# A change to a kernel

A Trainium2 kernel in raw Bass. Each change is traced through the code before it is run; then its result is given, and at the end why.

## The inputs

From the reference program:

~~~python
kernel_name = 'mk_recurrent_d1_jaxref_r8_98e8c6'
~~~

The reference program's inputs, by name, type and shape:

~~~text
L0_attn_hidden_states: float32 [8, 512, 128]
L0_attn_in_proj_w: float32 [512, 128]
L0_attn_conv_w: float32 [256, 32, 4]
L0_attn_conv_b: float32 [256]
L0_attn_ln_g: float32 [256]
L0_attn_ln_b: float32 [256]
L0_attn_fc_w: float32 [128, 256]
L0_attn_fc_b: float32 [128]
L0_attn_cproj_w: float32 [256, 128]
L0_attn_cproj_b: float32 [256]
L0_attn_out_w: float32 [128, 256]
L0_ffn_ln1_w: float32 [128]
L0_ffn_ln1_b: float32 [128]
L0_ffn_w_qkv: float32 [128, 384]
L0_ffn_w_proj: float32 [128, 128]
L0_ffn_ln2_w: float32 [128]
L0_ffn_ln2_b: float32 [128]
L0_ffn_gate_w: float32 [128, 8]
L0_ffn_gate_b: float32 [8]
L0_ffn_w1: float32 [8, 128, 512]
L0_ffn_w2: float32 [8, 512, 128]
~~~

## The kernel

This version passes the check below. Parts that the changes do not touch are left out, as marked.

~~~python
from contextlib import ExitStack
import numpy as np
import concourse.bass as bass
from concourse import mybir
F32 = mybir.dt.float32
FR = mybir.dt.float32r
BF16 = mybir.dt.bfloat16
I32 = mybir.dt.int32
U32 = mybir.dt.uint32
ALU = mybir.AluOpType
ACT = mybir.ActivationFunctionType
AX = mybir.AxisListType
P = 128
EPS = 1e-5
NB, L, D = 8, 512, 128
NT = L // P
CI = 256
NC = CI // P
TAPS = 4
H = 16
DK = D // H
HG = 4
NG = H // HG
PADL = TAPS - 1
NE = 8
HID = 512
NHC = HID // P
SCALE = float(DK) ** -0.5
ROW = 4 * D + 1
SEG = NB * L + 2 * P
TILE = 2 * P
N_TILES = NB * L // TILE + NE
# ... lines 33 to 39 stand in the diff
     ln1_w, ln1_b, w_qkv, w_proj, ln2_w, ln2_b, gate_w, gate_b, w_exp,
     ident_in, ones_pattern, expert_rank, segment_start, token_no, before, tile_no, tile_edges) = ins
    x_v = x.rearrange("b (t p) d -> b p t d", p=P)
# ... lines 43 to 46 left out
    with ExitStack() as ctx:
# ... lines 48 to 51 left out
        ps = ctx.enter_context(nc.psum_tensor("ps", [P, 8, 512], F32))
        prob = sb("prob", [P, 2 * HG, NT, L])
        blk_sb = prob[:, 7, 0:2, :].rearrange("p a n -> p (a n)").rearrange("p (j c n) -> p j c n", j=TAPS, c=NC)
# ... lines 55 to 57 left out
        ident = sb("ident", [P, P])
# ... lines 59 to 68 left out
        wqkv_sb = sb("wqkv_sb", [P, 3 * D])
        wproj_sb = sb("wproj_sb", [P, D])
        ln2w_sb = sb("ln2w_sb", [P, 1])
        ln2b_sb = sb("ln2b_sb", [P, 1])
        gw_sb = sb("gw_sb", [P, NE])
# ... lines 74 to 81 left out
        before_bf = sb("before_bf", [P, P], BF16)
        ones_bf = sb("ones_bf", [P, P], BF16)
        ones = sb("ones", [P, P])
# ... lines 85 to 91 left out
        s_bias = sb("s_bias", [P, 1])
# ... lines 93 to 102 left out
        xn1T = sb("xn1T", [P, L])
        qk_hl = sb("qk_hl", [P, 4, L], FR)
        q_st = sb("q_st", [P, NG, L], FR)
        k_one = sb("k_one", [P, H, L], FR)
        v_sb = sb("v_sb", [P, NT, H, 32])
# ... lines 108 to 116 left out
        h_rs = sb("h_rs", [P, NT])
        diag = sb("diag", [P, NT, P])
        rbc = sb("rbc", [P, L])
        zr = sb("zr", [P, L])
        zb = sb("zb", [P, L])
        tz = sb("tz", [P, L])
        s1 = sb("s1", [P, L])
        sT = sb("sT", [P, L])
        mx = sb("mx", [P, NG, NT, HG])
# ... lines 126 to 133 left out
        xn2 = row[:, :, 0:D]
        x2 = row[:, :, D:2 * D]
        s_tok = row[:, :, 2 * D:3 * D]
# ... lines 137 to 143 left out
        x3T = sb("x3T", [P, L])
        lg = sb("lg", [P, NT, NE])
# ... lines 146 to 149 left out
        hot = sb("hot", [P, NT, NE], BF16)
# ... lines 151 to 154 left out
        slot = sb("slot", [P, NT], U32)
# ... lines 156 to 205 left out
        S = {n: sem(n) for n in names}
# ... lines 207 to 209 left out
        stacked = [sem(f"stacked{half}") for half in range(2)]
        c_placed = [sem(f"c_placed{g}") for g in range(NG)]
        weights = [(ident[:], ident_in), (w_h_sb, w_h), (w_gT_sb[:], w_gT), (blk_sb, conv_blk), (cb_sb[:], conv_b),
                   (lng_sb[:], ln_g), (lnb_sb[:], ln_b), (fcT_sb[:], fcT), (fcb_sb[:], fc_b), (cproj_sb, cproj),
                   (cpb_sb[:], cproj_b), (outT_sb[:], outT), (ln1w_sb[:], ln1_w), (ln1b_sb[:], ln1_b), (wqkv_sb[:], w_qkv),
                   (wproj_sb[:], w_proj), (ln2w_sb[:], ln2_w), (ln2b_sb[:], ln2_b), (gw_sb[:], gate_w), (gb_sb[:], gate_b),
# ... lines 216 to 220 left out
        def expert_tiles(eng, step):
            for r in range(BUFS):
                step(r, r, True, False)
            with eng.Fori(1, PASSES - 1) as n:
                for r in range(BUFS):
                    step(n * BUFS + r, r, False, False)
            for r in range(BUFS):
# ... lines 228 to 233 stand in the diff
            with eng.Fori(2, NB - 1) as b:
                body(b, False, False, False)
            body(NB - 1, False, False, True)
        with nc.Block() as block:
            @block.sync
            def _(sp):
# ... lines 240 to 245 left out
                def spill_qk(b, first):
                    sp.wait_ge(S["qk_split"], 2 * b + 2)
                    sp.dma_start(qk_dram, qk_hl[:].bitcast(F32)).then_inc(S["qk_spilled"], 16)
                def stack_qk(b, first, half):
# ... lines 250 to 252 left out
                    else:
                        part(sp)
                        sp.wait_ge(S["e_done"], H * NT * (b - 1) + H * NT // 2 * (half + 1))
                    groups = slice(half * NG // 2, (half + 1) * NG // 2)
                    for copy, (q_piece, k_piece) in enumerate(((0, 2), (1, 2), (0, 3))):
                        rows = slice(32 * copy, 32 * copy + 32)
                        src = qk_dram[:, q_piece, :].rearrange("(g r) n -> r g n", g=NG)[:, groups, :]
                        sp.dma_start(q_st[rows, groups, :].bitcast(F32), src).then_inc(stacked[half], 16)
                        for j in range(HG):
# ... lines 262 to 264 left out
                            sp.dma_start(dst.bitcast(F32), src).then_inc(stacked[half], 16)
# ... lines 266 to 268 left out
                def body(b, first, second, last):
# ... lines 270 to 272 left out
                    if not first:
                        sp.wait_ge(S["scattered"], 64 * b)
                    sp.dma_start(x_row, x_v[b]).then_inc(S["xrow_loaded"], 16)
                    for g in range(NG):
                        sp.wait_ge(S["crow_ready"], NG * b + g + 1)
                        sp.dma_start(q_st[C_ROW:C_ROW + 2 * HG, g, :].bitcast(F32),
                                     crow[:].bitcast(F32)).then_inc(c_placed[g], 16)
                    if not last:
                        for half in range(2):
                            sp.wait_ge(stacked[half], 240 * b + 240)
# ... lines 283 to 285 left out
                sp.wait_ge(S["scattered"], 64 * NB)
                sp.wait_ge(S["tiles_ready"], 3)
                sp.wait_ge(S["pad_set"], 2)
                for e in range(NE):
                    at = sp.value_load(pad_row[0:1, e:e + 1], min_val=0, max_val=NE * SEG - TILE)
# ... lines 291 to 307 left out
            def _(pe):
                mm = nc.tensor.matmul
                tr = nc.tensor.transpose
                pe.wait_ge(S["wts_loaded"], 16 * len(weights))
                pe.wait_ge(S["setup_dve"], 3)
# ... lines 313 to 322 left out
                for c in range(NC):
                    mm(ps[:, 4, 0:1], outT_sb[:, c, :], cpb_sb[:, c:c + 1], start=(c == 0), stop=(c == NC - 1))
                for c in range(NC):
                    last = mm(ps[:, 5, 0:D], cproj_sb[:, c, :], outT_sb[:, c, :], start=(c == 0), stop=(c == NC - 1))
                last.then_inc(S["setup_pe"], 1)
                def p_transpose(b):
                    pe.wait_ge(S["xn_ready"], b + 1)
                    for t in range(NT):
                        last = tr(ps[:, 0, t * P:(t + 1) * P], xn[:, t, :], ident[:])
                    last.then_inc(S["xT_done"], 1)
                    for t in range(NT):
                        last = tr(ps[:, 1, t * P:(t + 1) * P], xn1[:, t, :], ident[:])
                    last.then_inc(S["xT_done"], 1)
                def p_qk(b):
                    pe.wait_ge(S["xn1T_ready"], b + 1)
# ... lines 338 to 358 stand in the diff
                    pe.wait_ge(S["sq_ready"], 2 * b + 2)
                    for c in range(NC):
                        mm(ps[0:32, 4, :], ones[:, 0:32], hm[:, c, :], start=(c == 0), stop=(c == NC - 1),
                           skip_group_check=True)
                        last = mm(ps[32:64, 4, :], ones[:, 0:32], sq[:, c, :], start=(c == 0), stop=(c == NC - 1),
                                  skip_group_check=True)
                    last.then_inc(S["sums_done"], 1)
                def a_stat_transpose(b):
                    pe.wait_ge(S["srow_ready"], b + 1)
                    part(pe)
                    for t in range(NT):
                        last = tr(ps[:, 5, t * 64:(t + 1) * 64], srow[:, t * P:(t + 1) * P], ident[0:64, 0:64])
                    last.then_inc(S["statT_done"], 1)
                def a_z(b):
                    for c in range(NC):
                        last = mm(ps[:, 6, :], fcc[:, c, :], hm[:, c, :], start=(c == 0), stop=(c == NC - 1))
# ... lines 375 to 381 stand in the diff
                        mm(ps[:, 7, :], outT_sb[:, c, :], hm[:, c, :], start=(c == 0), stop=False)
                    pe.wait_ge(S["s1_ready"], b + 1)
                    mm(ps[:, 7, :], w_so[:], s1[:], start=False, stop=True).then_inc(S["sT_done"], 1)
                def a_s_transpose(b):
                    pe.wait_ge(S["sT_ready"], b + 1)
                    pe.wait_ge(S["zr_ready"], b + 1)
# ... lines 388 to 403 stand in the diff
                    for t in range(NT):
                        last = tr(ps[0:2 * HG, 7, t * P:(t + 1) * P], negc[:, g, t, :].bitcast(F32), ident[:])
                    last.then_inc(S["cT_done"], 1)
                def e_step(b, first, g, k):
                    n = g * HG * NT + k
                    if not (first and n < 2):
                        pe.wait_ge(S["exp_done"], H * NT * b + n - 1)
                    mt = k % NT
                    mm(ps[:, 4 + n % 2, :], k_one[:, g * HG + k // NT, mt * P:(mt + 1) * P], q_st[:, g, :],
                       start=True, stop=True).then_inc(S["e_done"], 1)
                def pv(b, g, mt):
                    if mt == 0:
                        pe.wait_ge(S["exp_done"], H * NT * b + HG * NT * (g + 1))
# ... lines 417 to 424 left out
                def y_transpose(b, g):
# ... lines 426 to 428 left out
                    for t in range(NT):
                        last = tr(ps[:, 7, t * P:(t + 1) * P], yraw[:, t * P:(t + 1) * P], ident[:])
                    last.then_inc(S["yT_done"], 1)
                def f_y(b):
                    pe.wait_ge(S["ynorm_ready"], NG * b + NG)
                    for t in range(NT):
                        last = tr(ps[:, 2, t * P:(t + 1) * P], ytok[:, t].rearrange("p g j d -> p (g j d)"), ident[:])
                    last.then_inc(S["ytT_done"], 1)
                def f_proj(b):
                    pe.wait_ge(S["yTs_ready"], b + 1)
                    for t in range(NT):
                        last = mm(ps[:, 3, t * D:(t + 1) * D], yTs[:, t * P:(t + 1) * P], wproj_sb[:], start=True,
                                  stop=True, skip_group_check=True)
                    last.then_inc(S["proj_done"], 1)
# ... lines 443 to 468 stand in the diff
                pe.wait_ge(S["setup_act"], 2)
                p_transpose(0)
# ... lines 471 to 549 stand in the diff
                                    pe.wait_ge(S["crow_ready"], NG * b + NG)
                                y_transpose(b, g - 2)
                    for mt in range(NT):
# ... lines 553 to 558 left out
                f_xn2(NB - 1)
# ... lines 560 to 603 left out
                pe.wait_ge(S["base_ready"], NB + 1)
# ... lines 605 to 608 left out
            def _(act):
                A = nc.scalar.activation
                act.preload_act_table(ACT.Exp)
                act.wait_ge(S["setup_pe"], 1)
                A(wc[:].rearrange("p j c -> p (j c)"), ps[:, 0:2, :].rearrange("p k n -> p (k n)"), ACT.Copy,
                  scale=0.5).then_inc(S["setup_act"], 1)
                act.wait_ge(S["setup_pe"], 3)
                A(w_so[:], ps[:, 5, 0:D], ACT.Copy, scale=0.5).then_inc(S["setup_act"], 1)
                def p_xT(b, first):
                    act.wait_ge(S["xT_done"], 2 * b + 1)
                    if not first:
                        act.wait_ge(S["conv_done"], 2 * b)
                    A(xnT[:, PADL:PADL + L], ps[:, 0, :], ACT.Copy).then_inc(S["xnT_ready"], 1)
# ... lines 622 to 624 left out
                    A(xn1T[:], ps[:, 1, :], ACT.Identity, bias=ln1b_sb[:], scale=ln1w_sb[:]).then_inc(S["xn1T_ready"], 1)
                def p_v(b, first):
                    act.wait_ge(S["v_done"], b + 1)
                    if first:
                        act.wait_ge(S["ones_set"], 6)
# ... lines 630 to 636 stand in the diff
                p_v(0, True)
                def exp_step(b, first, g, k):
                    n = g * HG * NT + k
                    act.wait_ge(S["e_done"], H * NT * b + n + 1)
# ... lines 641 to 645 left out
                    A(prob[:, (g % 2) * HG + k // NT, k % NT, :], ps[:, 4 + n % 2, :], ACT.Exp,
                      scale=SCALE).then_inc(S["exp_done"], 1)
                def y_copy(b, g, first):
                    act.wait_ge(S["pv_done"], NG * b + g + 1)
# ... lines 650 to 655 stand in the diff
                        act.wait_ge(S["proj_done"], b)
                    A(yTs[:], ps[:, 2, :], ACT.Copy).then_inc(S["yTs_ready"], 1)
                def f_x3T(b, first):
# ... lines 659 to 665 stand in the diff
                        if not first:
                            act.wait_ge(S["u_ready"], 2 * b)
                        A(th[:, c, :], ps[:, 4 + c, :], ACT.Tanh, scale=0.5).then_inc(S["tanh_ready"], 1)
# ... lines 669 to 671 left out
                    for c in range(NC):
# ... lines 673 to 675 left out
                        A(sq[:, c, :], hm[:, c, :], ACT.Square).then_inc(S["sq_ready"], 1)
# ... lines 677 to 679 left out
                    A(srow[:], ps[0:64, 4, :], ACT.Copy).then_inc(S["srow_ready"], 1)
                    if not first:
                        f_x3T(b - 1, second)
# ... lines 683 to 705 stand in the diff
                                p_xT(b + 1, False)
                    y_copy(b, NG - 1, first)
                batches(act, body)
# ... lines 709 to 711 left out
                def x3_scale(i, r, start):
# ... lines 713 to 715 left out
                    A(x3s[r % 2], ps[:, r % 2, 0:TILE], ACT.Identity, bias=ln2b_sb[:], scale=ln2w_sb[:])\
                        .then_inc(S["x3s_ready"], 1)
                def gelu(i, r, start):
                    for half in range(2):
                        act.wait_ge(S["hid_done"], 2 * i + half + 1)
# ... lines 721 to 724 left out
                def y_out(i, r, start):
# ... lines 726 to 728 left out
                    A(yTe, ps[:, 4 + r % 2, 0:TILE], ACT.Copy).then_inc(S["yTe_ready"], 1)
                def tanh_half(i, r, start):
# ... lines 731 to 733 left out
                    A(te, fe, ACT.Tanh, scale=0.5).then_inc(S["te_ready"], 1)
# ... lines 735 to 745 left out
            def _(pool):
                G = nc.gpsimd
                def p_norm(b, first):
# ... lines 749 to 754 left out
                    G.tensor_tensor(x_rs[:], x_ve[:], neg_half[:], ALU.pow).then_inc(S["xp_chain"], 1)
                    pool.wait_ge(S["xp_chain"], chain + 1)
                    G.tensor_tensor(x_tmp[:, 0, :], x_mv[:, :, 1], x_rs[:], ALU.mult).then_inc(S["xp_chain"], 1)
                    pool.wait_ge(S["xp_chain"], chain + 2)
                    G.tensor_tensor(x_tmp[:, 1, :], x_tmp[:, 0, :], x_rs[:], ALU.mult).then_inc(S["xp_chain"], 1)
                    pool.wait_ge(S["xp_chain"], chain + 3)
                    part(pool)
                    G.tensor_scalar(x_tmp[:, 2, :], x_tmp[:, 1, :], EPS, None, ALU.add).then_inc(S["xp_chain"], 1)
                    pool.wait_ge(S["xp_chain"], chain + 4)
                    G.tensor_tensor(x_r1[:], x_tmp[:, 2, :], neg_half[:], ALU.pow).then_inc(S["x_r1"], 1)
                    for t in range(NT):
                        G.tensor_scalar(xn[:, t, :], x_tok[:, t, :], x_mv[:, t, 0:1], x_rs[:, t:t + 1],
                                        ALU.subtract, ALU.mult).then_inc(S["xn_part"], 1)
# ... lines 768 to 773 left out
                def scatter_rows(b):
                    pool.wait_ge(S["slot_ready"], b + 1)
                    pool.wait_ge(S["stok_ready"], b + 1)
# ... lines 777 to 780 left out
                    for t in range(NT):
                        G.indirect_dma_start(rows_dram, bass.IndirectOffsetOnAxis(slot[:, t:t + 1], 0), row[:, t, :],
                                             None, bounds_check=NE * SEG - 1, oob_is_err=False)\
                            .then_inc(S["scattered"], 16)
                pool.wait_ge(S["ones_set"], 8)
                p_norm(0, True)
                def f_norm(b, first):
# ... lines 788 to 791 left out
                    G.tensor_tensor(f_rs[:], f_ve[:], neg_half[:], ALU.pow).then_inc(S["f_rs_ready"], 1)
                    if not first:
                        pool.wait_ge(S["scattered"], 64 * b)
# ... lines 795 to 801 left out
                def number_rows(b):
                    G.tensor_scalar(no_row, no_now[:], 1.0, None, ALU.mult).then_inc(S["norow_ready"], 1)
                    pool.wait_ge(S["norow_ready"], b + 1)
                    part(pool)
                    G.tensor_scalar(no_now[:], no_now[:], float(L), None, ALU.add).then_inc(S["no_next"], 1)
                def body(b, first, second, last):
# ... lines 808 to 813 left out
                    G.tensor_scalar(xres[:].rearrange("p t d -> p (t d)"), xn[:].rearrange("p t d -> p (t d)"), 1.0,
                                    None, ALU.mult).then_inc(S["xres_ready"], 1)
                    if not first:
                        number_rows(b - 1)
                    pool.wait_ge(S["h_var_ready"], b + 1)
# ... lines 819 to 824 stand in the diff
                    if not first:
                        pool.wait_ge(S["s1_ready"], b)
                        part(pool)
                    G.tensor_scalar(zb[:], zr[:], fc_bias[:, 0:1], None, ALU.add).then_inc(S["zb_ready"], 1)
                    if not last:
                        p_norm(b + 1, False)
                G.tensor_scalar(no_now[:], tok_sb[:], 1.0, None, ALU.mult).then_inc(S["no_next"], 1)
# ... lines 832 to 835 left out
                G.memset(pad.rearrange("p h r -> p (h r)"), 0.0).then_inc(S["pad_set"], 1)
                pool.wait_ge(S["pad_set"], 1)
                G.memset(pad[:, :, 4 * D:4 * D + 1], NO_TOKEN).then_inc(S["pad_set"], 1)
                def weigh_store(i, r, start, end):
# ... lines 840 to 842 left out
                    G.tensor_tensor(sg, rt[r][:, :, 2 * D:3 * D], ge, ALU.mult).then_inc(S["sg_ready"], 1)
# ... lines 844 to 854 left out
            def _(dve):
                V = nc.vector
                V.memset(ones[:], 1.0).then_inc(S["ones_set"], 1)
                V.memset(neg_half[:], -0.5).then_inc(S["ones_set"], 1)
                V.memset(mean_w[:], 1.0 / CI).then_inc(S["setup_dve"], 1)
                V.memset(xnT[:, 0:PADL], 0.0).then_inc(S["setup_dve"], 1)
                V.memset(v_sb[:].rearrange("p t h d -> p (t h d)"), 0.0).then_inc(S["ones_set"], 1)
                dve.wait_ge(S["wts_loaded"], 16 * len(weights))
                dve.wait_ge(S["ones_set"], 3)
                V.memset(v_sb[:, :, :, DK:DK + 1], 1.0).then_inc(S["ones_set"], 1)
                V.tensor_tensor(fcg, fcT_sb[:], lng_sb[:].rearrange("p (c o) -> p c o", o=1).to_broadcast([P, NC, D]),
                                ALU.mult).then_inc(S["setup_dve"], 1)
# ... lines 867 to 873 left out
                V.tensor_copy(q_st[:], zero).then_inc(S["ones_set"], 1)
                V.tensor_copy(before_bf[:], before_sb[:])
                V.tensor_copy(ones_bf[:], ones[:]).then_inc(S["ones_set"], 1)
                V.tensor_copy(base[:], seg_sb[:]).then_inc(S["base_ready"], 1)
                V.memset(zeros8[:], 0.0).then_inc(S["ones_set"], 1)
                V.tensor_scalar(half_cb[:], cb_sb[:], 0.5, None, ALU.mult).then_inc(S["setup_dve"], 1)
# ... lines 880 to 893 left out
                def p_split(b, first):
                    for i in range(2):
# ... lines 896 to 900 left out
                        V.tensor_tensor(qk_hl[:, 2 * i + 1, :], ps[:, 2 + i, :], qk_hl[:, 2 * i, :].bitcast(F32),
                                        ALU.subtract).then_inc(S["qk_split"], 1)
                p_stats(0, True)
                dve.wait_ge(S["setup_pe"], 3)
                V.tensor_tensor(fcc[:], fcg, ps[:, 2, 0:D].rearrange("p (o d) -> p o d", o=1).to_broadcast([P, NC, D]),
                                ALU.subtract).then_inc(S["setup_dve"], 1)
                V.tensor_tensor(fc_bias[:], ps[:, 3, 0:1], fcb_sb[:], ALU.add).then_inc(S["setup_dve"], 1)
                V.tensor_copy(s_bias[:], ps[:, 4, 0:1]).then_inc(S["setup_dve"], 1)
                V.tensor_scalar(h_mean[:], ones[:, 0:NT], 0.0, None, ALU.mult).then_inc(S["setup_dve"], 1)
                dve.wait_ge(S["setup_dve"], 8)
                p_split(0, True)
                def reduce_max(b, first, n):
                    head, pair = n // 2, n % 2
                    g, j = head // HG, head % HG
# ... lines 915 to 921 stand in the diff
                    if not first:
                        dve.wait_ge(S["cT_done"], NG * b)
                    V.tensor_scalar(negc[:, g, :, 0:HG], mx[:, g, :, :], -1.0, None, ALU.mult).then_inc(S["negh_ready"], 1)
                    dve.wait_ge(S["negh_ready"], NG * b + g + 1)
                    V.scalar_tensor_tensor(negc[:, g, :, HG:2 * HG], mx[:, g, :, :], -1.0,
                                           negc[:, g, :, 0:HG].bitcast(F32), ALU.mult, ALU.subtract)\
                        .then_inc(S["negc_ready"], 1)
                def c_row(b, first, g):
                    dve.wait_ge(S["cT_done"], NG * b + g + 1)
                    if g > 0:
                        dve.wait_ge(c_placed[g - 1], 16 * b + 16)
                    elif not first:
                        dve.wait_ge(c_placed[NG - 1], 16 * b)
                    V.tensor_copy(crow[:], ps[0:2 * HG, 7, :]).then_inc(S["crow_ready"], 1)
                def y_norm(b, first, g):
# ... lines 937 to 942 left out
                    V.reciprocal(rden[:], yv[:, :, :, DK]).then_inc(S["rden_ready"], 1)
                    dve.wait_ge(S["rden_ready"], NG * b + g + 1)
                    V.tensor_tensor(ytok[:, :, g, :, :], yv[:, :, :, 0:DK],
                                    rden[:].rearrange("p t (j o) -> p t j o", o=1).to_broadcast([P, NT, HG, DK]),
                                    ALU.mult).then_inc(S["ynorm_ready"], 1)
                def f_stats(b, first):
                    dve.wait_ge(S["proj_done"], b + 1)
                    dve.wait_ge(S["xres_ready"], b + 1)
                    if not first:
                        dve.wait_ge(S["scattered"], 64 * b)
# ... lines 953 to 965 left out
                def a_u(b, first, c):
# ... lines 967 to 969 left out
                    V.scalar_tensor_tensor(u[:, c, :], th[:, c, :], 1.0, ps[:, 4 + c, :], ALU.add,
                                           ALU.mult).then_inc(S["u_ready"], 1)
                def a_hm(b, first, c):
                    dve.wait_ge(S["conv_done"], 2 * b + c + 1)
                    dve.wait_ge(S["u_ready"], 2 * b + c + 1)
                    if not first:
                        dve.wait_ge(S["sT_done"], b)
                        dve.wait_ge(S["sq_ready"], 2 * b)
                    V.scalar_tensor_tensor(hm[:, c, :], ps[:, 6 + c, :], half_cb[:, c:c + 1], u[:, c, :], ALU.add,
                                           ALU.mult).then_inc(S["hm_ready"], 1)
                def body(b, first, second, last):
# ... lines 981 to 997 stand in the diff
                    sums = ps[:, 5, 0:4 * 64].rearrange("p (t r) -> p t r", t=NT)
                    V.tensor_scalar(h_mean[:], sums[:, :, 0], 1.0 / CI, None, ALU.mult).then_inc(S["h_chain"], 1)
                    dve.wait_ge(S["h_chain"], chain + 1)
                    V.tensor_tensor(h_msq[:], h_mean[:], h_mean[:], ALU.mult).then_inc(S["h_chain"], 1)
                    dve.wait_ge(S["h_chain"], chain + 2)
                    V.scalar_tensor_tensor(h_var[:], sums[:, :, 32], 1.0 / CI, h_msq[:], ALU.mult,
# ... lines 1004 to 1040 stand in the diff
                    c_row(b, first, 1)
                    if not last:
                        p_stats(b + 1, False)
                    for n in range(18, 24):
# ... lines 1045 to 1053 stand in the diff
                    if not last:
                        p_split(b + 1, False)
                    for g in range(NG - 2):
                        y_norm(b, first, g)
                def step(ins, name, count):
                    ins.then_inc(S[name], 1)
                    dve.wait_ge(S[name], count)
                def wide(a):
                    return a.rearrange("p (t o) -> p t o", o=1).to_broadcast([P, NT, NE])
                def over_tiles(a):
                    return a.rearrange("p (o e) -> p o e", o=1).to_broadcast([P, NT, NE])
# ... lines 1065 to 1071 stand in the diff
                    step(V.tensor_tensor(lg_sc[:], lg_eq[:], over_tiles(erank_sb[:]), ALU.mult), "r_chain", c + 4)
                    step(V.tensor_reduce(lg_first[:], lg_sc[:], AX.X, ALU.max), "r_chain", c + 5)
                    if not first:
                        dve.wait_ge(S["rank_done"], b)
# ... lines 1076 to 1083 stand in the diff
                    V.tensor_tensor(place[:], ranks.rearrange("p (t e) -> p t e", t=NT),
                                    over_tiles(base[:]), ALU.add).then_inc(S["r_chain"], 1)
                    dve.wait_ge(S["r_chain"], c + 6)
                    V.tensor_tensor(base[:], base[:], totals, ALU.add).then_inc(S["base_ready"], 1)
                    dve.wait_ge(S["base_ready"], b + 2)
                    V.tensor_tensor(place_hot[:], place[:], hot[:], ALU.mult).then_inc(S["r_chain"], 1)
                    dve.wait_ge(S["r_chain"], c + 7)
                    V.tensor_reduce(slot_f[:], place_hot[:], AX.X, ALU.add).then_inc(S["slotf_ready"], 1)
                    dve.wait_ge(S["slotf_ready"], b + 1)
                    if not first:
                        dve.wait_ge(S["scattered"], 64 * b)
                    V.tensor_copy(slot[:], slot_f[:]).then_inc(S["slot_ready"], 1)
# ... lines 1096 to 1101 left out
                dve.wait_ge(S["base_ready"], NB + 1)
# ... lines 1103 to 1120 left out
                def combine(i, r, start, end):
# ... lines 1122 to 1134 left out
                    V.scalar_tensor_tensor(ge, te, 1.0, fe, ALU.add, ALU.mult).then_inc(S["ge_ready"], 1)
# ... lines 1136 to 1139 left out
def kernel(L0_attn_hidden_states, L0_attn_in_proj_w, L0_attn_conv_w, L0_attn_conv_b, L0_attn_ln_g, L0_attn_ln_b,
# ... lines 1141 to 1196 left out
    ins = [nc.dram_tensor(f"{n}_dram", a.shape, mybir.dt.from_np(a.dtype), kind="ExternalInput").ap()
# ... lines 1198 to 1202 left out
~~~

## The check

Each version is built for the chip and then run in the instruction-level simulator with its race detector on. The run must end, and the outputs must be finite and agree with the reference within bounds. A version can fail by a data race, a semaphore race, a deadlock, NaN or inf, wrong values, a read of memory that it has not written, or a refusal by the build. The simulator fills memory that was never written with NaN and refuses most reads of bytes that still belong to an earlier tile. The race detector takes semaphore waits and drains, with what follows from them, as order. Queue order serves between TensorE's matmuls and transposes, except in the row-tile case below; on another engine it does not order a compute instruction's write after an earlier compute instruction's read, whatever the distance. It also counts as data races, when nothing orders them, two engines on one PSUM bank and 32-partition quadrant, reads included; two matmuls from different row tiles of one tiling mode into one bank and quadrant; and two Pool instructions in which different Q7 cores both read or both write the same 16 partitions, the cores being counted from each operand's start partition. A wait on an engine's compute instruction covers its earlier compute instructions. Most reads of SBUF or PSUM bytes last written under another tensor's name are refused, padding included.

## Change 1, to the kernel above

~~~diff
--- before.py
+++ after.py
@@ -33,7 +33,8 @@
 BUFS = 4
 PASSES = N_TILES // BUFS
 NO_TOKEN = 2.0 ** 20
-R_COL = 256
+LEAD = 11
+N_PAIRS = H * NT // 2
 C_ROW = 96
 def fused_block(nc, ins, out):
     (x, w_h, w_gT, conv_blk, conv_b, ln_g, ln_b, fcT, fc_b, cproj, cproj_b, outT,
@@ -228,6 +229,8 @@
                 step((PASSES - 1) * BUFS + r, r, False, True)
         def loads_of(i, r):
             return 16 // BUFS * (i - r) + 16
+        def slot_of(n):
+            return 0 if n < LEAD else n % 2
         def batches(eng, body):
             body(0, True, False, False)
             body(1, False, True, False)
@@ -338,21 +341,22 @@
                     mm(ps[:, 2, :], wqkv_sb[:, 0:D], xn1T[:], start=True, stop=True).then_inc(S["qk_done"], 1)
                     mm(ps[:, 3, :], wqkv_sb[:, D:2 * D], xn1T[:], start=True, stop=True).then_inc(S["qk_done"], 1)
                 def p_v(b):
-                    pe.wait_ge(S["xnT_ready"], b + 1)
                     pe.wait_ge(S["xn1T_ready"], b + 1)
-                    for t in range(NT):
-                        last = mm(ps[:, 0, t * D:(t + 1) * D], xn1T[:, t * P:(t + 1) * P], wqkv_sb[:, 2 * D:3 * D],
+                    pe.wait_ge(S["qk_split"], 2 * b + 1)
+                    for t in range(NT):
+                        last = mm(ps[:, 2, t * D:(t + 1) * D], xn1T[:, t * P:(t + 1) * P], wqkv_sb[:, 2 * D:3 * D],
                                   start=True, stop=True, skip_group_check=True)
                     last.then_inc(S["v_done"], 1)
                 def a_gate(b, c):
                     pe.wait_ge(S["xnT_ready"], b + 1)
                     mm(ps[:, 4 + c, :], w_gT_sb[:, c * P:(c + 1) * P], xnT[:, PADL:PADL + L],
                        start=True, stop=True).then_inc(S["gate_done"], 1)
-                def a_conv(b, c):
-                    for j in range(TAPS):
+                def a_conv(b, c, half):
+                    for j in (2 * half, 2 * half + 1):
                         last = mm(ps[:, 6 + c, :], wc[:, j, c * P:(c + 1) * P], xnT[:, j:j + L],
                                   start=(j == 0), stop=(j == TAPS - 1))
-                    last.then_inc(S["conv_done"], 1)
+                    if half:
+                        last.then_inc(S["conv_done"], 1)
                 def a_sums(b):
                     pe.wait_ge(S["hm_ready"], 2 * b + 2)
                     pe.wait_ge(S["u_ready"], 2 * b + 2)
@@ -375,7 +379,7 @@
                     last.then_inc(S["z_done"], 1)
                 def a_rbc(b):
                     pe.wait_ge(S["diag_ready"], b + 1)
-                    mm(ps[:, 5, :], ones[:], diag[:].rearrange("p t n -> p (t n)"), start=True,
+                    mm(ps[:, 7, :], ones[:], diag[:].rearrange("p t n -> p (t n)"), start=True,
                        stop=True).then_inc(S["rbc_done"], 1)
                 def a_out(b):
                     for c in range(NC):
@@ -388,16 +392,16 @@
                     for t in range(NT):
                         last = tr(ps[:, 6, t * P:(t + 1) * P], sT[:, t * P:(t + 1) * P], ident[:])
                     last.then_inc(S["stok_done"], 1)
-                def m_pair(b, first, n):
+                def m_pair(b, n):
                     head, pair = n // 2, n % 2
-                    slot = n % 2
-                    if not (first and n < 2):
-                        pe.wait_ge(S["max_done"], H * 2 * b + n - 1)
+                    if 0 < n < LEAD:
+                        pe.wait_ge(S["max_done"], N_PAIRS * b + n)
+                    if n > LEAD:
+                        pe.wait_ge(S["max_done"], N_PAIRS * b + n - 1)
                     for i in range(2):
                         t = 2 * pair + i
-                        last = mm(ps[:, 2 * slot + i, :], q_st[0:C_ROW, head // HG, t * P:(t + 1) * P],
-                                  k_one[0:C_ROW, head, :],
-                                  start=True, stop=True)
+                        last = mm(ps[:, 2 * slot_of(n) + i, :], q_st[0:C_ROW, head // HG, t * P:(t + 1) * P],
+                                  k_one[0:C_ROW, head, :], start=True, stop=True)
                     last.then_inc(S["m_done"], 1)
                 def c_transpose(b, g):
                     pe.wait_ge(S["negc_ready"], NG * b + g + 1)
@@ -443,26 +447,26 @@
                 def f_xn2(b):
                     pe.wait_ge(S["xn2_ready"], b + 1)
                     for t in range(NT):
-                        last = tr(ps[:, 7, t * P:(t + 1) * P], xn2[:, t, :], ident[:])
+                        last = tr(ps[:, 2, t * P:(t + 1) * P], xn2[:, t, :], ident[:])
                     last.then_inc(S["xn2T_done"], 1)
                 def r_logits(b):
                     pe.wait_ge(S["x3T_ready"], b + 1)
                     for t in range(NT):
-                        last = mm(ps[:, 5, R_COL + t * NE:R_COL + (t + 1) * NE], x3T[:, t * P:(t + 1) * P], gw_sb[:],
+                        last = mm(ps[:, 3, t * NE:(t + 1) * NE], x3T[:, t * P:(t + 1) * P], gw_sb[:],
                                   start=True, stop=True, skip_group_check=True)
                     last.then_inc(S["lg_done"], 1)
                 def r_ranks(b):
                     pe.wait_ge(S["hot_ready"], b + 1)
                     for t in range(NT):
-                        at = R_COL + (NT + t) * NE
+                        at = (NT + t) * NE
                         for earlier in range(t):
-                            mm(ps[:, 5, at:at + NE], ones_bf[:], hot[:, earlier, :], start=(earlier == 0),
+                            mm(ps[:, 3, at:at + NE], ones_bf[:], hot[:, earlier, :], start=(earlier == 0),
                                stop=False, skip_group_check=True)
-                        mm(ps[:, 5, at:at + NE], before_bf[:], hot[:, t, :], start=(t == 0), stop=True,
+                        mm(ps[:, 3, at:at + NE], before_bf[:], hot[:, t, :], start=(t == 0), stop=True,
                            skip_group_check=True)
-                    at = R_COL + 2 * NT * NE
-                    for t in range(NT):
-                        last = mm(ps[:, 5, at:at + NE], ones_bf[:], hot[:, t, :], start=(t == 0), stop=(t == NT - 1),
+                    at = 2 * NT * NE
+                    for t in range(NT):
+                        last = mm(ps[:, 3, at:at + NE], ones_bf[:], hot[:, t, :], start=(t == 0), stop=(t == NT - 1),
                                   skip_group_check=True)
                     last.then_inc(S["rank_done"], 1)
                 pe.wait_ge(S["setup_dve"], 8)
@@ -471,79 +475,85 @@
                 p_qk(0)
                 p_v(0)
                 def body(b, first, second, last):
+                    pe.wait_ge(S["xn1T_ready"], b + 1)
+                    pe.wait_ge(stacked[0], 240 * b + 240)
                     if not first:
                         y_transpose(b - 1, NG - 2)
+                    m_pair(b, 0)
+                    if not first:
                         pe.wait_ge(S["exp_done"], H * NT * b)
                     a_gate(b, 0)
                     if not first:
                         y_transpose(b - 1, NG - 1)
                     a_gate(b, 1)
-                    a_conv(b, 0)
-                    if not first:
-                        pe.wait_ge(S["qk_split"], 2 * b + 2)
+                    m_pair(b, 1)
+                    a_conv(b, 0, 0)
+                    m_pair(b, 2)
+                    a_conv(b, 0, 1)
+                    m_pair(b, 3)
+                    pe.wait_ge(S["v_ready"], b + 1)
+                    pe.wait_ge(S["qk_split"], 2 * b + 2)
+                    if not first:
                         f_y(b - 1)
-                    a_conv(b, 1)
+                    a_conv(b, 1, 0)
+                    m_pair(b, 4)
+                    a_conv(b, 1, 1)
+                    m_pair(b, 5)
                     if not first:
                         f_proj(b - 1)
-                    pe.wait_ge(S["v_ready"], b + 1)
-                    pe.wait_ge(S["xn1T_ready"], b + 1)
-                    pe.wait_ge(stacked[0], 240 * b + 240)
-                    m_pair(b, first, 0)
-                    if first:
-                        pe.wait_ge(S["qk_split"], 2)
-                    else:
+                    m_pair(b, 6)
+                    a_sums(b)
+                    m_pair(b, 7)
+                    a_stat_transpose(b)
+                    a_z(b)
+                    m_pair(b, 8)
+                    if not first:
+                        f_xn2(b - 1)
+                    c_transpose(b, 0)
+                    m_pair(b, 9)
+                    if not first:
                         pe.wait_ge(S["x2_ready"], b)
-                    m_pair(b, first, 1)
-                    a_sums(b)
-                    for n in range(2, 4):
-                        m_pair(b, first, n)
-                    a_stat_transpose(b)
-                    if not first:
-                        f_xn2(b - 1)
-                    a_z(b)
-                    for n in range(4, 6):
-                        m_pair(b, first, n)
-                    if not first:
-                        pe.wait_ge(S["h_var_ready"], b + 1)
                         r_logits(b - 1)
-                    for n in range(6, 9):
-                        m_pair(b, first, n)
+                    m_pair(b, 10)
                     if not first:
                         r_ranks(b - 1)
-                    for n in range(9, 11):
-                        m_pair(b, first, n)
-                    if not first:
-                        pe.wait_ge(S["base_ready"], b + 1)
+                    pe.wait_ge(S["crow_ready"], NG * b + 1)
                     a_rbc(b)
-                    for n in range(11, 13):
-                        m_pair(b, first, n)
-                    if not first:
-                        pe.wait_ge(S["x3T_ready"], b)
-                    c_transpose(b, 0)
-                    for n in range(13, 16):
-                        m_pair(b, first, n)
-                    pe.wait_ge(S["crow_ready"], NG * b + 1)
-                    a_out(b)
-                    a_s_transpose(b)
-                    pe.wait_ge(S["stok_ready"], b + 1)
-                    pe.wait_ge(S["rbc_ready"], b + 1)
+                    pe.wait_ge(S["h_var_ready"], b + 1)
+                    pe.wait_ge(S["srow_ready"], b + 1)
                     pe.wait_ge(stacked[1], 240 * b + 240)
                     for g in range(NG):
                         pe.wait_ge(c_placed[g], 16 * b + 16)
                         for k in range(HG * NT):
                             e_step(b, first, g, k)
-                            if g < 2 and k % 2 == 0:
-                                m_pair(b, first, (g + 2) * 8 + k // 2)
-                            if g > 0 and k % 4 == 1:
+                            n = LEAD + 11 * g + k - (k + 1) // 3
+                            if g < 2 and k % 3 != 2 and n < N_PAIRS:
+                                if n == LEAD and not first:
+                                    pe.wait_ge(S["x3T_ready"], b)
+                                    pe.wait_ge(S["base_ready"], b + 1)
+                                m_pair(b, n)
+                            if (g, k) == (1, 3):
+                                pe.wait_ge(S["stok_ready"], b + 1)
+                            if g > 0 and k % 4 == 3:
                                 pv(b, g - 1, k // 4)
-                            if k == 3 and g < NG - 1:
-                                c_transpose(b, g + 1)
+                            if (g, k) == (0, 9):
+                                pe.wait_ge(S["rbc_ready"], b + 1)
+                                c_transpose(b, 1)
+                            if (g, k) == (0, 12):
+                                pe.wait_ge(S["crow_ready"], NG * b + 2)
+                                a_out(b)
+                            if (g, k) == (1, 1):
+                                a_s_transpose(b)
+                            if (g, k) == (1, 5):
+                                c_transpose(b, 2)
+                            if (g, k) == (2, 3):
+                                c_transpose(b, 3)
                             if g == 2 and k == 2 and not last:
-                                pe.wait_ge(S["max_done"], H * 2 * (b + 1))
+                                pe.wait_ge(S["max_done"], N_PAIRS * (b + 1))
                                 p_transpose(b + 1)
                             if g == 2 and k == 8 and not last:
                                 p_qk(b + 1)
-                            if g == 2 and k == 12 and not last:
+                            if g == 3 and k == 2 and not last:
                                 p_v(b + 1)
                             if g > 1 and k == 8:
                                 if g == 2:
@@ -630,7 +640,7 @@
                     else:
                         act.wait_ge(S["pv_done"], NG * b)
                     for t in range(NT):
-                        last = A(v_sb[:, t, :, 0:DK], ps[:, 0, t * D:(t + 1) * D].rearrange("p (h d) -> p h d", h=H),
+                        last = A(v_sb[:, t, :, 0:DK], ps[:, 2, t * D:(t + 1) * D].rearrange("p (h d) -> p h d", h=H),
                                  ACT.Copy)
                     last.then_inc(S["v_ready"], 1)
                 p_xT(0, True)
@@ -650,6 +660,22 @@
                     if not (first and g == 0):
                         act.wait_ge(S["yT_done"], NG * b + g)
                     A(yraw[:], ps[:, 6, :], ACT.Copy).then_inc(S["yraw_ready"], 1)
+                def s_tanh(b, first):
+                    act.wait_ge(S["zb_ready"], b + 1)
+                    if not first:
+                        act.wait_ge(S["s1_ready"], b)
+                    A(tz[:], zb[:], ACT.Tanh, scale=0.5).then_inc(S["tz_ready"], 1)
+                def s_bias_add(b, first):
+                    act.wait_ge(S["sT_done"], b + 1)
+                    act.wait_ge(S["setup_dve"], 8)
+                    if not first:
+                        act.wait_ge(S["stok_done"], b)
+                    A(sT[:], ps[:, 7, :], ACT.Identity, bias=s_bias[:]).then_inc(S["sT_ready"], 1)
+                def s_copy(b, first):
+                    act.wait_ge(S["stok_done"], b + 1)
+                    if not first:
+                        act.wait_ge(S["scattered"], 64 * b)
+                    A(s_tok, ps[:, 6, :].rearrange("p (t d) -> p t d", t=NT), ACT.Copy).then_inc(S["stok_ready"], 1)
                 def f_yTs(b, first):
                     act.wait_ge(S["ytT_done"], b + 1)
                     if not first:
@@ -659,7 +685,7 @@
                     act.wait_ge(S["xn2T_done"], b + 1)
                     if not first:
                         act.wait_ge(S["lg_done"], b)
-                    A(x3T[:], ps[:, 7, :], ACT.Identity, bias=ln2b_sb[:], scale=ln2w_sb[:]).then_inc(S["x3T_ready"], 1)
+                    A(x3T[:], ps[:, 2, :], ACT.Identity, bias=ln2b_sb[:], scale=ln2w_sb[:]).then_inc(S["x3T_ready"], 1)
                 def body(b, first, second, last):
                     for c in range(NC):
                         act.wait_ge(S["gate_done"], 2 * b + c + 1)
@@ -683,23 +709,16 @@
                     act.wait_ge(S["rbc_done"], b + 1)
                     if not first:
                         act.wait_ge(S["zr_ready"], b)
-                    A(rbc[:], ps[:, 5, :], ACT.Copy).then_inc(S["rbc_ready"], 1)
-                    act.wait_ge(S["zb_ready"], b + 1)
-                    if not first:
-                        act.wait_ge(S["s1_ready"], b)
-                    A(tz[:], zb[:], ACT.Tanh, scale=0.5).then_inc(S["tz_ready"], 1)
-                    act.wait_ge(S["sT_done"], b + 1)
-                    act.wait_ge(S["setup_dve"], 8)
-                    if not first:
-                        act.wait_ge(S["stok_done"], b)
-                    A(sT[:], ps[:, 7, :], ACT.Identity, bias=s_bias[:]).then_inc(S["sT_ready"], 1)
-                    act.wait_ge(S["stok_done"], b + 1)
-                    if not first:
-                        act.wait_ge(S["scattered"], 64 * b)
-                    A(s_tok, ps[:, 6, :].rearrange("p (t d) -> p t d", t=NT), ACT.Copy).then_inc(S["stok_ready"], 1)
+                    A(rbc[:], ps[:, 7, :], ACT.Copy).then_inc(S["rbc_ready"], 1)
                     for g in range(NG):
                         for k in range(HG * NT):
                             exp_step(b, first, g, k)
+                            if (g, k) == (0, 5):
+                                s_tanh(b, first)
+                            if (g, k) == (0, 14):
+                                s_bias_add(b, first)
+                            if (g, k) == (1, 2):
+                                s_copy(b, first)
                             if g > 0 and k == HG * NT - 1:
                                 y_copy(b, g - 1, first)
                             if g == 2 and k == 4 and not last:
@@ -819,6 +838,12 @@
                     if not first:
                         pool.wait_ge(S["diag_ready"], b)
                     G.tensor_tensor(h_rs[:], h_ve[:], neg_half[:], ALU.pow).then_inc(S["h_rs_ready"], 1)
+                    pool.wait_ge(S["h_rs_ready"], b + 1)
+                    if not first:
+                        pool.wait_ge(S["rbc_done"], b)
+                    G.tensor_tensor(diag[:], ident[:].rearrange("p (o n) -> p o n", o=1).to_broadcast([P, NT, P]),
+                                    h_rs[:].rearrange("p (t o) -> p t o", o=1).to_broadcast([P, NT, P]),
+                                    ALU.mult).then_inc(S["diag_ready"], 1)
                     if not first:
                         scatter_rows(b - 1)
                     pool.wait_ge(S["zr_ready"], b + 1)
@@ -915,7 +940,7 @@
                     dve.wait_ge(S["m_done"], H * 2 * b + n + 1)
                     if n % 8 == 0 and not first:
                         dve.wait_ge(S["negc_ready"], NG * b)
-                    V.tensor_reduce(mx[:, g, 2 * pair:2 * pair + 2, j], ps[:, 2 * (n % 2):2 * (n % 2) + 2, :], AX.X,
+                    V.tensor_reduce(mx[:, g, 2 * pair:2 * pair + 2, j], ps[:, 2 * slot_of(n):2 * slot_of(n) + 2, :], AX.X,
                                     ALU.max).then_inc(S["max_done"], 1)
                 def split_max(b, first, g):
                     dve.wait_ge(S["max_done"], H * 2 * b + 8 * (g + 1))
@@ -981,17 +1006,21 @@
                     chain = 3 * b + 1
                     if not first:
                         y_norm(b - 1, second, NG - 2)
+                    reduce_max(b, first, 0)
                     a_u(b, first, 0)
                     if not first:
                         y_norm(b - 1, second, NG - 1)
                     a_u(b, first, 1)
+                    reduce_max(b, first, 1)
+                    reduce_max(b, first, 2)
                     a_hm(b, first, 0)
+                    reduce_max(b, first, 3)
+                    reduce_max(b, first, 4)
                     a_hm(b, first, 1)
-                    reduce_max(b, first, 0)
+                    reduce_max(b, first, 5)
                     if not first:
                         f_stats(b - 1, second)
-                    for n in range(1, 4):
-                        reduce_max(b, first, n)
+                    reduce_max(b, first, 6)
                     dve.wait_ge(S["statT_done"], b + 1)
                     if not first:
                         dve.wait_ge(S["h_rs_ready"], b)
@@ -1004,37 +1033,29 @@
                                            ALU.subtract).then_inc(S["h_chain"], 1)
                     dve.wait_ge(S["h_chain"], chain + 3)
                     V.tensor_scalar(h_ve[:], h_var[:], 0.0, EPS, ALU.max, ALU.add).then_inc(S["h_var_ready"], 1)
-                    for n in range(4, 7):
-                        reduce_max(b, first, n)
+                    reduce_max(b, first, 7)
+                    split_max(b, first, 0)
+                    reduce_max(b, first, 8)
+                    c_row(b, first, 0)
+                    reduce_max(b, first, 9)
                     if not first:
                         r_first(b - 1, second)
-                    for n in range(7, 9):
-                        reduce_max(b, first, n)
-                    split_max(b, first, 0)
-                    dve.wait_ge(S["h_rs_ready"], b + 1)
-                    if not first:
-                        dve.wait_ge(S["rbc_done"], b)
-                    V.tensor_tensor(diag[:], ident[:].rearrange("p (o n) -> p o n", o=1).to_broadcast([P, NT, P]),
-                                    h_rs[:].rearrange("p (t o) -> p t o", o=1).to_broadcast([P, NT, P]),
-                                    ALU.mult).then_inc(S["diag_ready"], 1)
+                    reduce_max(b, first, 10)
                     if not first:
                         r_place(b - 1, second)
-                    for n in range(9, 12):
-                        reduce_max(b, first, n)
+                    reduce_max(b, first, 11)
                     dve.wait_ge(S["z_done"], b + 1)
                     dve.wait_ge(S["rbc_ready"], b + 1)
                     if not first:
                         dve.wait_ge(S["zb_ready"], b)
                     V.tensor_tensor(zr[:], ps[:, 6, :], rbc[:], ALU.mult).then_inc(S["zr_ready"], 1)
-                    reduce_max(b, first, 12)
-                    c_row(b, first, 0)
-                    reduce_max(b, first, 13)
+                    for n in range(12, 15):
+                        reduce_max(b, first, n)
                     dve.wait_ge(S["tz_ready"], b + 1)
                     if not first:
                         dve.wait_ge(S["sT_done"], b)
                     V.scalar_tensor_tensor(s1[:], tz[:], 1.0, zb[:], ALU.add, ALU.mult).then_inc(S["s1_ready"], 1)
-                    for n in range(14, 16):
-                        reduce_max(b, first, n)
+                    reduce_max(b, first, 15)
                     split_max(b, first, 1)
                     reduce_max(b, first, 16)
                     reduce_max(b, first, 17)
@@ -1045,9 +1066,8 @@
                         reduce_max(b, first, n)
                     split_max(b, first, 2)
                     reduce_max(b, first, 24)
-                    reduce_max(b, first, 25)
                     c_row(b, first, 2)
-                    for n in range(26, 32):
+                    for n in range(25, 32):
                         reduce_max(b, first, n)
                     split_max(b, first, 3)
                     c_row(b, first, 3)
@@ -1065,7 +1085,7 @@
                 def r_first(b, first):
                     c = 7 * b
                     dve.wait_ge(S["lg_done"], b + 1)
-                    step(V.tensor_tensor(lg[:], ps[:, 5, R_COL:R_COL + NT * NE].rearrange("p (t e) -> p t e", t=NT),
+                    step(V.tensor_tensor(lg[:], ps[:, 3, 0:NT * NE].rearrange("p (t e) -> p t e", t=NT),
                                          over_tiles(gb_sb[:]), ALU.add), "r_chain", c + 1)
                     step(V.tensor_reduce(lg_top[:], lg[:], AX.X, ALU.max), "r_chain", c + 2)
                     step(V.tensor_tensor(lg_eq[:], lg[:], wide(lg_top[:]), ALU.is_equal), "r_chain", c + 3)
@@ -1076,8 +1096,8 @@
                     V.tensor_tensor(hot[:], lg_sc[:], wide(lg_first[:]), ALU.is_equal).then_inc(S["hot_ready"], 1)
                 def r_place(b, first):
                     c = 7 * b
-                    ranks = ps[:, 5, R_COL + NT * NE:R_COL + 2 * NT * NE]
-                    totals = ps[:, 5, R_COL + 2 * NT * NE:R_COL + (2 * NT + 1) * NE]
+                    ranks = ps[:, 3, NT * NE:2 * NT * NE]
+                    totals = ps[:, 3, 2 * NT * NE:(2 * NT + 1) * NE]
                     dve.wait_ge(S["hot_ready"], b + 1)
                     dve.wait_ge(S["rank_done"], b + 1)
                     dve.wait_ge(S["base_ready"], b + 1)
~~~

### Trace

1. The diff in order.
   - Constants: `R_COL` goes; `LEAD = 11`, `N_PAIRS = 32` and `slot_of` arrive.
   - PE: `p_v` moves from bank 0 to 2; `a_conv` is split in halves; `a_rbc` moves from bank 5 to 7; `m_pair` gets new slots and waits; `f_xn2` moves from bank 7 to 2; router logits and ranks move from bank 5 to 3; the body is reordered.
   - ACT: `p_v` and `f_x3T` read bank 2, and rbc is read from bank 7. `s_tanh`, `s_bias_add` and `s_copy` sit among the exps.
   - Pool: takes over `diag`.
   - DVE: new `reduce_max` slots, new body order, router reads from bank 3.

2. Pair numbers. The prologue issues n = 0..10. In the loop, n = 11 + 11g + k - (k+1)//3 with k%3 != 2. For g=0, k=0,1,3,4,6,7,9,10,12,13,15 gives 11..21. For g=1, k=0 gives 22, k=13 gives 31, and k=15 gives 32, which `n < N_PAIRS` drops. DVE reduces 0..31 once each in order: 0,1,2,3,4,5,6,7,8,9,10,11,12-14,15,16,17,18-23,24,25-31. Counts agree.

3. Slots. For n<11 the banks are 0,1, and `max_done >= 32b+n` means pair n-1 is reduced. n=11 uses banks 2,3. n=12 uses 0,1 and waits 32b+11, so pair 10 is reduced. n=13 uses 2,3 and waits 32b+12, so pair 11 is reduced. n=31 waits 32b+30, covering pair 29. No bank is rewritten under a reduction.

4. Does n=0 overwrite the transposes in banks 0,1? ACT's last read there increments `xn1T_ready`, and the body first waits for b+1, which also covers the earlier xnT copy. Its operands are covered by `stacked[0] >= 240b+240`: half 0 serves heads 0..7, n<16. n=16 comes at (0,7), after the `stacked[1]` wait. Closed.

5. Bank 2. `p_qk` fills it and DVE's i=0 split reads it. `p_v` waits `qk_split >= 2b+1`; two increments per batch make that the i=0 split. ACT reads v, then PE waits `v_ready` b+1 before `f_y` writes bank 2. `f_proj` waits `yTs_ready`, so bank 2 is free for `f_xn2`. Pair 11 waits `x3T_ready` b. For b=0, `v_ready` is unconditional.

6. Is there a cycle at `v_ready`? `f_y(b-1)` now follows that wait, so ACT must run `p_v(b)` before `f_yTs(b-1)`. Those calls are in left-out lines. The printed `p_v` needs only `v_done` and `pv_done >= 4b`, both produced earlier. Nothing printed shows the bad order; this remains a residual doubt.

7. Bank 3. The proj result is consumed before `x2_ready` b, and PE waits for it before `r_logits`. Ranks go to columns 32..63 and totals to 64..71, matching the DVE reads. Pairs 0..10 never touch banks 2,3. Pair 11 waits `base_ready` b+1; the initial 1 plus b placements gives b+1, the totals read. The p_qk of the next batch at (2,8) follows `max_done` 32(b+1).

8. Bank 7. Conv 1 is read by `a_hm(1)`; `a_sums` waits `hm_ready`. `c_transpose(0)` is read by `c_row(0)`; PE waits `crow_ready` 4b+1 before `a_rbc`. ACT copies rbc; PE waits `rbc_ready` at (0,9) before `c_transpose(1)`. `crow_ready` 4b+2 precedes `a_out` at (0,12). `a_s_transpose` at (1,1) waits `sT_ready`, so `c_transpose(2)` at (1,5) is free. The `c_placed[2]` wait at g=2 implies `crow_ready` 4b+3 through SP, before `c_transpose(3)`. `y_transpose(b,0)` waits `crow_ready` 4b+4. Each handoff has a wait.

9. Banks 4,5,6. E-step 0 writes bank 4 after `srow_ready`; step 1 writes bank 5 after `h_var_ready`, past DVE's last read of `sums`. `a_z` writes bank 6 after hm is read; `a_s_transpose` waits `zr_ready`; `stok_ready` is waited at (1,3) before the first `pv`. Gates write 4,5 after `exp_done` 64b. The split conv groups interleave with matmuls into banks 0,1 only, so the start flag in another bank does not clear their written bits; the Trainium skill's PSUM page confines that clear to one bank and its quadrants.

10. Deadlock, early part. DVE order: y_norm 2, r0, u0, y_norm 3, u1, r1, r2, hm0, r3, r4, hm1, r5, f_stats, r6, stats, r7, split 0, r8, c_row 0, r9, r_first, r10, r_place, r11. PE m4 needs r3, behind hm0, whose conv 0 finished before m3. m6 needs r5, behind hm1, whose conv 1 finished before m5. m7 needs r6, behind f_stats, whose `f_proj` precedes m6. DVE stats need `a_stat_transpose`, behind m7, which needs only r6. `c_transpose(0)` needs split 0, before r8. r_first needs logits, issued after m9, which needs only r8. m10 needs r9, before r_first; ranks follow m10. No cycle.

11. Deadlock, loop. `a_rbc` needs diag; Pool makes it after `h_var_ready`, before the scatter. ACT `s_tanh` after (0,5) needs zb, hence zr after r11; pair 11 is at (0,0). DVE waits for tz after r14; pair 14 is at (0,4), and pair 17 at (0,9) needs r15, released by tz. e_step n=7 needs exp 5, done before `s_tanh`. `a_out` at (0,12) precedes ACT's wait after (0,14). `s_copy` after (1,2) needs `a_s_transpose` at (1,1), while PE's `stok_ready` wait is at (1,3). `c_transpose(2)` needs split 2 after r23; pair 26 at (1,4) needs r24, before c_row 2. Runs through.

12. Moving the start-of-body waits ahead of `y_transpose(b-1,2)`: `stacked[0]` depends on the split, spill and e_done, not on ACT's last y_copy. That copy may itself wait on yT_done, but nothing feeding stacked[0] waits on it.

13. Pool diag uses SBUF operands only and waits `h_rs_ready` b+1 and `rbc_done` b. The next h_rs write waits `diag_ready`. Partitions match per core. Legal and ordered.

14. Reuse: tz waits `s1_ready`, sT waits `stok_done`, s_tok waits `scattered` 64b, rbc waits `zr_ready`. `y_copy` at (1,15) needs the last `pv(b,0,3)` at (1,15), issued without needing a later ACT step. After the batches, logits in bank 3 follow the x3T/xn2 chain, and `base_ready` NB+1 precedes the experts.

15. Weighing: the riskiest new access is pair 11 in banks 2,3 after router use, closed by `x3T_ready` b and `base_ready` b+1. The only remaining doubt is the unseen ACT order in step 6. The forecast is a pass.

Verdict before the run: it passes the check (chance of passing: 82 in 100).

### Result

The version passed the check.

## Why change 1 passed

A near version deadlocked:

~~~text
DeadlockException: Deadlock detected!
simulate(): machine quiescent with 19 timeline(s) still parked — deadlock:
  core 0 I-1054: parked on SemWait { wait: SyncWait { sync_type: semaphore, id: 145, ant_name: Some("stok_ready"), wait_mode: sem_ge_imm, wait_value: Some(1), wait_reg: None }, receive_overhead_ns: 12 }
  core 0 I-124: parked on SemWait { wait: SyncWait { sync_type: semaphore, id: 154, ant_name: Some("crow_ready"), wait_mode: sem_ge_imm, wait_value: Some(3), wait_reg: None }, receive_overhead_ns: 0 }
[cut]
~~~

From that version to this one:

~~~diff
--- before.py
+++ after.py
@@ -533,4 +533,6 @@
                                     pe.wait_ge(S["base_ready"], b + 1)
                                 m_pair(b, n)
+                            if (g, k) == (1, 3):
+                                pe.wait_ge(S["stok_ready"], b + 1)
                             if g > 0 and k % 4 == 3:
                                 pv(b, g - 1, k // 4)
@@ -543,5 +545,4 @@
                             if (g, k) == (1, 1):
                                 a_s_transpose(b)
-                                pe.wait_ge(S["stok_ready"], b + 1)
                             if (g, k) == (1, 5):
                                 c_transpose(b, 2)
~~~

The easiest place to break is the handoff of bank 6 from the s transpose to `pv`. The PE must hold `pv(b, 0, 0)`, due at (1,3), until `s_copy` has read bank 6. On ACT, `s_copy` stands after `exp_step` (1,2), which waits for `e_done` of that step. So the PE must issue e_step (1,2) before it waits for `stok_ready`. Here the wait sits under `if (g, k) == (1, 3)`, after e_steps (1,2) and (1,3) and directly before `pv`. e_step (1,3), n = 19, needs only `exp_done` 64b+18, so `s_copy` does not block it.

The near version put the wait directly after `a_s_transpose(b)` at (1,1). The PE then waited for `s_copy`, ACT's earlier `exp_step` (1,2) waited for `e_done` 64b+19, and e_step (1,2) stood behind the PE's wait. The message shows `stok_ready` parked at 1, so batch 0. The value 3 on `crow_ready` fits SP's wait for g = 2: `c_transpose(b, 2)` at (1,5) was never reached.

The deciding rule comes from the code: each queue runs its waits in order, so a wait must not precede work that its own signal needs.

On a chip. No chip run of this version is shown, and a pass in the simulator leaves that open.

The trace in hindsight. Step 11 decided it: it sets `s_copy` after (1,2) against the PE's wait at (1,3), the very lines that the near version's deadlock turns on. One detail there is false: "pair 26 at (1,4) needs r24". At (1,4) n = 22 + 4 - 1 = 25, with the wait at 32b+24, so r23; pair 26 comes at (1,6), and it is that pair that needs r24. The conclusion stands, since r24 precedes `c_row` 2 and pair 24 is issued at (1,3).

Step 6 rested on left-out ACT calls for `p_v` and `f_yTs`; the pass settles for the simulator that no cycle arises there. Step 12 also leaned on partly printed SP code.

To carry over. When a wait and the copy it waits for are placed inside two engines' interleaved loops, list what the copying engine must finish before that copy, and check that the waiting engine issues all of it ahead of its wait while the wait still precedes the bank's next write.
